# A change to a kernel

A Trainium2 kernel in raw Bass. Each change is traced through the code before it is run; then its result is given, and at the end why.

## The inputs

The reference program's inputs, by name, type and shape:

~~~text
L0_attn_x: float32 [8, 1024, 256]
L0_attn_w_down_q: float32 [128, 256]
L0_attn_w_down_kv: float32 [128, 256]
L0_attn_w_up_q: float32 [1024, 128]
L0_attn_w_up_k: float32 [1024, 128]
L0_attn_w_up_v: float32 [1024, 128]
L0_attn_w_out: float32 [256, 1024]
L0_attn_ln_scale: float32 [256]
L0_attn_ln_bias: float32 [256]
L0_ffn_gate_W: float32 [256, 8]
L0_ffn_W1: float32 [8, 256, 128]
L0_ffn_b1: float32 [8, 128]
L0_ffn_W2: float32 [8, 128, 256]
L0_ffn_b2: float32 [8, 256]
L0_ffn_Ws1: float32 [256, 128]
L0_ffn_bs1: float32 [128]
L0_ffn_Ws2: float32 [128, 256]
L0_ffn_bs2: float32 [256]
L0_ffn_route_scale: float32 []
~~~

## The kernel

This version passes the check below. Parts that the changes do not touch are left out, as marked.

~~~python
import concourse.bass as bass
from concourse import mybir
from contextlib import ExitStack
class Once:
    def __init__(self, eng):
        self.eng, self.seen = eng, {}
    def wait_ge(self, sem, value):
        if self.seen.get(sem.name, 0) < value:
            self.eng.wait_ge(sem, value)
            self.seen[sem.name] = value
class Signal:
    def __init__(self, sem, by=1, begun=0):
        self.sem, self.by, self.at, self.n = sem, by, {}, begun
    def expect(self, keys):
        for key in keys:
            self.n += self.by
            self.at[key if isinstance(key, tuple) else (key,)] = self.n
        return self
    def __call__(self, *key):
        return self.sem, self.at[key]
    def past(self, *key):
        return self.sem, self.at.get(key, 0)
class Banks:
    def __init__(self, n, uses):
        self.of = {use: i % n for i, use in enumerate(uses)}
        self.before = {use: uses[i - n] if i >= n else None for i, use in enumerate(uses)}
def macaron_kernel(nc, a, out):
    fp32, fp32r, bf16 = mybir.dt.float32, mybir.dt.float32r, mybir.dt.bfloat16
    ALU, ACT, AX = mybir.AluOpType, mybir.ActivationFunctionType, mybir.AxisListType
    NB, S, D = 8, 1024, 256
    T = S // 128
    E, H = 8, 128
    NE = E + 1
    G = 2 * E + 1
    GK = 32 + G
    GF0 = 64
    NP = 8
    GP = 2
    NPT = 6
    NAT = 4
    NH = 4
    NX = 3
    EPS = 1e-5
    SCALE = 0.125
    BIG = 3.0e38
    LAG = 3
    AHEAD = 3
    def rows(x, b):
        return x[b * S:(b + 1) * S, :].rearrange("(i p) d -> p i d", p=128)
    x1 = nc.dram_tensor("x1", [NB * S, D], fp32, kind="Internal").ap()
    x2 = nc.dram_tensor("x2", [NB * S, D], fp32, kind="Internal").ap()
    ctx = ExitStack()
    X0 = ctx.enter_context(nc.sbuf_tensor("X0", [128, T, D], fp32))
    Y0 = ctx.enter_context(nc.sbuf_tensor("Y0", [128, T, D], fp32))
    def once():
        return [("stats", i) for i in range(4)] + [("spread", 0), None, None] + [("norm", i) for i in range(4)]
    counts = {}
    def ffn(tag, src, dst, first_done, norms_after):
        with ExitStack() as local:
            def sb(name, shape, dt):
                return local.enter_context(nc.sbuf_tensor(tag + name, shape, dt))
            def sig(name, by=1):
                before = counts.get(name)
                counts[name] = now = Signal(before.sem if before else ctx.enter_context(nc.semaphore("f" + name)), by,
                                            before.n if before else 0)
                return now
# ... lines 67 to 70 left out
            GB = [sb(f"GB{i}", [128, E, 512], fp32) for i in range(2)]
# ... lines 72 to 76 left out
            XB = [X0] + [sb(f"XB{i}", [128, T, D], fp32) for i in range(1, NX)]
            XH = [sb(f"XH{i}", [128, 2, S], fp32r) for i in range(2)]
            XL = [sb(f"XL{i}", [128, 2, S], fp32r) for i in range(2)]
            ST, MV, RS = sb("ST", [128, T, 6], fp32), sb("MV", [128, T, 2], fp32), sb("RS", [128, T], fp32)
            HALF = sb("HALF", [128, T], fp32)
            EG, SC = sb("EG", [128, T * E], fp32), sb("SC", [128, T, E], fp32)
# ... lines 83 to 85 left out
            DN, WA, WB = sb("DN", [128, T], fp32), sb("WA", [128, T], fp32), sb("WB", [128, T], fp32)
            GF = sb("GF", [128, T, E], fp32)
            G2 = sb("G2", [128, T, GF0 + E], fp32r)
            GT = [sb(f"GT{i}", [GK, S], fp32r) for i in range(2)]
            GR = [sb(f"GR{i}", [GF0 + E, S], fp32) for i in range(2)]
            GD = [nc.dram_tensor(f"{tag}GD{i}", [E, S], fp32, kind="Internal").ap() for i in range(2)]
            HB = [sb(f"HB{i}", [128, 512], fp32) for i in range(NH)]
            GF32 = [sb(f"GF32{i}", [128, 512], fp32) for i in range(NH)]
            GH = [sb(f"GH{i}", [128, 512], fp32r) for i in range(NH)]
            GL = [sb(f"GL{i}", [128, 512], fp32r) for i in range(NH)]
            PO = local.enter_context(nc.psum_tensor(tag + "PO", [128, 1024], fp32))
            PS = [local.enter_context(nc.psum_tensor(f"{tag}PS{i}", [128, 512], fp32)) for i in range(2)]
            PM = [local.enter_context(nc.psum_tensor(f"{tag}PM{i}", [128, 512], fp32)) for i in range(4)]
            units = [(b, t, e) for b in range(NB) for t in range(2) for e in range(NE)]
            N = len(units)
            last_unit = {b: 18 * b + 17 for b in range(NB)}
            def prepare(b):
                normed = [s and (s[0], b, 0, s[1]) for s in once()] if b or not first_done else []
                picks = [("pick", b, i) for i in range(8)]
                return (normed + [None] + [("turn", b, t, c) for t in range(2) for c in range(2)] + [None]
                        + [("logit", b, t) for t in range(2)] + [None, ("choose", b)] + picks
                        + [None] * 4 + [("gates", b)])
            def after():
                again = [s and (s[0], NB, r, s[1]) for r in range(2) for s in once()]
                return [None] * (2 * LAG + 2) + [("next", 0), None, None] + again if norms_after else []
# ... lines 111 to 132 left out
            def named(*names):
                return [step for step in order if step[0] in names]
# ... lines 135 to 156 left out
            def gate_ready(n):
                return gated(n) if units[n][2] < E else acted(n)
            wide = Banks(3, [s for s in order if s[0] in ("turn", "up")])
            wides = PS + PM[3:]
            narrow = Banks(3, [u for s in named("logit", "choose", "gates")
                               for u in ([s] if s[0] != "gates" else [s + (0,), s + (1,)])])
            def freed(use):
                if use[0] == "turn":
                    return low(*use[1:])
                if use[0] == "up":
                    return acted(use[1])
                if use[0] == "logit":
                    return logit_out(*use[1:])
                if use[0] == "choose":
                    return sigm(use[1])
                return gate_out(use[1], use[2])
            def tensor(pe):
                def take(ring, use):
                    if ring.before[use]:
                        pe.wait_ge(*freed(ring.before[use]))
                    return ring.of[use]
                for step in order:
# ... lines 179 to 229 left out
                    elif name == "down":
# ... lines 231 to 235 left out
                        for i in range(4):
                            o, tok = PO[:, i * D:(i + 1) * D], slice(i * 128, (i + 1) * 128)
                            if n and e == 0 and i % 2 == 0:
                                before = units[n - 1]
                                pe.wait_ge(*added(before[0], before[1], i // 2))
                            pe.eng.matmul(o, GH[n % NH][:, tok], W2h[:, cols], start=e == 0 and i % 2 == 0, stop=False,
                                          skip_group_check=True)
# ... lines 243 to 246 left out
                        if e == NE - 1:
                            pe.wait_ge(*gate_out(b, 1))
                            for i in range(4):
                                tok = slice(t * 512 + i * 128, t * 512 + (i + 1) * 128)
                                pe.eng.matmul(PO[:, i * D:(i + 1) * D], GT[b % 2][:, tok], b2s[:, :], start=False,
                                              stop=True, skip_group_check=True).then_inc(biased.sem)
            def scalar(act):
                act.wait_ge(*small(5))
                act.wait_ge(*pool_w("zero"))
                act.eng.activation(gWp[:, :, 0:E], gWf[:, :].rearrange("p (c e) -> p c e", c=2), ACT.Copy).then_inc(act_w.sem)
                for step in order:
# ... lines 258 to 266 left out
                    elif name == "turn":
# ... lines 268 to 271 left out
                        act.eng.activation(XH[b % 2][:, c, t * 512:(t + 1) * 512], wides[wide.of[step]][:, :],
                                           ACT.Copy).then_inc(high.sem)
                    elif name == "logit":
                        _, b, t = step
# ... lines 276 to 279 left out
                    elif name == "choose":
                        _, b = step
                        act.wait_ge(*lined(b))
                        act.wait_ge(*picked.past(b - 1))
                        act.eng.activation(EG[:, :], PM[narrow.of[step]][:, 0:T * E], ACT.Exp, scale=-1.0).then_inc(sigm.sem)
                    elif name == "gates":
                        _, b = step
                        for t in range(2):
                            bank, sl = PM[narrow.of[step + (t,)]], slice(t * 512, (t + 1) * 512)
                            act.wait_ge(*gate_t(b, t))
                            if b > 1:
                                act.wait_ge(*biased(b - 2, 1, 3))
                                act.wait_ge(*landed[t](b - 2))
                            act.eng.activation(GR[b % 2][GF0:, sl], bank[GF0:GF0 + E, :], ACT.Copy).then_inc(gate_out.sem)
                            act.eng.activation(GT[b % 2][:, sl], bank[0:GK, :], ACT.Copy).then_inc(gate_out.sem)
                    elif name == "up":
                        n = step[1]
# ... lines 297 to 307 left out
            def vector(dve):
                def then(ins):
                    ins.then_inc(picked.sem)
                    then.done += 1
                    dve.wait_ge(picked.sem, then.done)
                then.done = picked(0)[1] - 26
                def wide_of(x):
                    return x[:, :].unsqueeze(2).broadcast_to([128, T, E])
                descending = desc[:, :].unsqueeze(1).broadcast_to([128, T, E])
                for step in order:
# ... lines 318 to 323 left out
                    elif name in ("stats", "spread", "norm"):
                        _, b, r, i = step
                        X = Y0 if r else X0 if b == NB else XB[b % NX]
# ... lines 327 to 356 left out
                    elif name == "turn":
                        _, b, t, c = step
                        sl = slice(t * 512, (t + 1) * 512)
                        dve.wait_ge(*high(b, t, c))
                        dve.eng.tensor_tensor(XL[b % 2][:, c, sl], wides[wide.of[step]][:, :], XH[b % 2][:, c, sl],
                                              ALU.subtract).then_inc(low.sem)
# ... lines 363 to 402 left out
                    elif name == "gate":
                        n = step[1]
                        b, t, e = units[n]
                        if e < E:
# ... lines 407 to 409 left out
                            dve.eng.tensor_tensor(GF32[n % NH][:, :], HB[n % NH][:, :], GB[t][:, e, :],
                                                  ALU.mult).then_inc(gated.sem)
                    elif name == "down":
                        n = step[1]
# ... lines 414 to 454 left out
            def sync(sp):
                def load(b):
                    sp.wait_ge(*stored[b % NX].past(b - NX))
                    sp.eng.dma_start(XB[b % NX][:, :, :], rows(src, b)).then_inc(loaded[b % NX].sem, 16)
# ... lines 459 to 467 left out
                for step in order:
                    name = step[0]
                    if name == "gates":
                        _, b = step
                        for t in range(2):
# ... lines 473 to 476 left out
                            for e in range(E):
                                sp.wait_ge(*spread[t][e].past(b - 2))
                            sp.eng.dma_start(GD[b % 2][:, sl], GR[b % 2][GF0:GF0 + E, sl]).then_inc(landed[t].sem, 16)
                        for t in range(2):
                            sl = slice(t * 512, (t + 1) * 512)
# ... lines 482 to 504 left out
            def _(eng):
                tensor(Once(eng))
            @block.scalar
            def _(eng):
                scalar(Once(eng))
            @block.vector
            def _(eng):
                vector(Once(eng))
            @block.gpsimd
            def _(eng):
                gpsimd(Once(eng))
            @block.sync
            def _(eng):
                sync(Once(eng))
    def attention(src, dst):
        with ExitStack() as local:
            def sb(name, shape, dt):
                return local.enter_context(nc.sbuf_tensor("at" + name, shape, dt))
            def sig(name, by=1):
                return Signal(ctx.enter_context(nc.semaphore("at" + name)), by)
            WD = [sb("WDq", [128, 2 * 128], fp32), sb("WDkv", [128, 2 * 128], fp32)]
            WU = [sb("WQ", [128, S], fp32), sb("WK", [128, S], fp32)]
            WV, WO = sb("WV", [128, S], fp32), sb("WO", [128, NP * D], fp32)
            COS, SIN = sb("COS", [128, S], fp32), sb("SIN", [128, S], fp32)
            lns = sb("lns", [128, 4], fp32)
            ident, identb, ones = sb("ident", [128, 128], fp32), sb("identb", [128, 128], bf16), sb("ones", [128, 64], fp32)
            XB, Y = [X0, sb("XB1", [128, T, D], fp32)], Y0
            ST, MV, RS = sb("ST", [128, T, 6], fp32), sb("MV", [128, T, 2], fp32), sb("RS", [128, T], fp32)
            HALF = sb("HALF", [128, T], fp32)
            C = [[sb(f"CQ{i}", [128, S], fp32), sb(f"CKV{i}", [128, S], fp32)] for i in range(2)]
            HT = sb("HT", [128, 2, 512], fp32)
            U = sb("U", [128, 2, S], fp32)
            R = [sb(f"R{i}", [128, 512], fp32) for i in range(2)]
            VT = [sb(f"VT{i}", [128, 512], fp32) for i in range(2)]
            QH, QL, KH, KL = ([sb(f"{x}{i}", [128, S], fp32r) for i in range(2)] for x in ("QH", "QL", "KH", "KL"))
            SH, ONE = sb("SH", [128, S], fp32r), sb("ONE", [128, 128], fp32r)
            V = [sb(f"V{i}", [128, T, 128], fp32) for i in range(2)]
            PT = [sb(f"PT{i}", [128, 2, 512], fp32) for i in range(NPT)]
            ACC = [sb(f"ACC{t}", [128, 2, 512], fp32) for t in range(2)]
            RSUM, RQ = sb("RSUM", [128, S], fp32), sb("RQ", [128, 16], fp32)
            RD = [nc.dram_tensor(f"atRD{i}", [2, S], fp32, kind="Internal").ap() for i in range(2)]
            AT = sb("AT", [128, NAT, S], fp32)
            NM, MF = sb("NM", [128, T, 2, 2], fp32), sb("MF", [128, T, 2], fp32)
            MC = sb("MC", [128, T, 2, 64], bf16)
            PO = local.enter_context(nc.psum_tensor("atPO", [128, 512], fp32))
            PS = [local.enter_context(nc.psum_tensor(f"atPS{i}", [128, 2, 512], fp32)) for i in range(2)]
            MX = local.enter_context(nc.psum_tensor("atMX", [128, 2, 512], fp32))
            OT = local.enter_context(nc.psum_tensor("atOT", [128, 512], fp32))
            HI = [slice(0, 64), slice(64, 128)]
            NN = NB * NP
            PER = 8
            begin, early, late, end = {}, {}, {}, {}
            def at(table, m, period, *steps):
                table.setdefault(PER * (m - 1) + period, []).extend(steps)
            TURNS = [(-19, late), (-12, late), (-11, late), (-8, late), (-7, late), (-5, early), (-4, early), (-4, late)]
            for m in range(NN):
                b, p = divmod(m, NP)
                if p == 0:
                    uses = [(name, b, t, i) for t in range(2) for name in ("turn", "latent") for i in range(2)]
                    for (period, table), use in zip(TURNS, uses):
                        at(table if b else early, m, period if b else -4, use)
                    if b:
                        again = [s and (s[0], b, r, s[1]) for r in range(2) for s in once()]
                        for i, step in enumerate(again):
                            at(end, m, -38 + i * 16 // len(again), *([step] if step else []))
                at(early, m, -3, ("raise", m, 0, 0))
                at(early, m, -2, ("raise", m, 1, 0))
                at(end, m, -2, ("rotate", m, 0, 0))
                at(early, m, -1, ("raise", m, 1, 1))
                at(end, m, -1, ("rotate", m, 1, 0))
                at(early, m, 0, ("raise", m, 0, 1))
                at(end, m, 0, ("rotate", m, 1, 1))
                at(early, m, 1, ("value", m, 0))
                at(end, m, 1, ("high", m, 1), ("rotate", m, 0, 1))
                at(early, m, 2, ("value", m, 1))
                at(end, m, 2, ("high", m, 0), ("klow", m), ("qlow", m))
                for t in range(2):
                    at(begin, m, 7 + 4 * t, ("minus", m, t))
                    at(late, m, 7 + 4 * t, ("row", m, t))
                    at(late, m, 14 + 4 * t, ("sum", m, t))
                at(end, m, 18, ("invert", m))
                at(end, m, 19, ("inverse", m), ("broadcast", m))
                at(end, m, 21, ("divide", m, 0), ("divide", m, 1))
                if p % GP == GP - 1:
                    for u, (period, table) in enumerate([(24, late), (25, late), (27, early), (28, early)]):
                        at(table, m, period, ("outward", m, u))
            for i, step in enumerate([("next", 0), None, None] + [s and (s[0], NB, 0, s[1]) for s in once()]):
                at(end, NN - 4, i, *([step] if step else []))
            order = []
            for g in range(-PER * 2, PER * NN + 3 * PER):
                n, r = divmod(g, PER)
                t, pair = r // 4, (2 * (r % 4), 2 * (r % 4) + 1)
                scores = [("score", n, t, j) for j in pair] if 0 <= n < NN else []
                n1, r1 = divmod(g - 1, PER)
                attends = [("attend", n1, r1 // 4, 2 * (r1 % 4) + i) for i in range(2)] if 0 <= n1 < NN else []
                m, q = divmod(g - 3, PER)
                mosts = [("most", m + 1, q, i) for i in range(2)] if 0 <= m + 1 < NN else []
                order += begin.get(g, []) + mosts[:1] + scores + mosts[1:] + early.get(g, []) + attends
                order += [("gather",) + s[1:] for s in attends if s[3]] + late.get(g, []) + end.get(g, [])
            def events(*names):
                return [step[1:] for step in order if step[0] in names]
            SEQ = {(0, 0): 0, (1, 0): 1, (1, 1): 2, (0, 1): 3}
            LAST = {0: (1, 0), 1: (0, 1)}
            heads, halves = [(n,) for n in range(NN)], [(n, t) for n in range(NN) for t in range(2)]
            small, ups, outs = sig("w0", 16).expect(range(4)), sig("w1", 16).expect(range(4)), sig("w2", 16).expect(range(2))
            loaded = [sig(f"ld{i}", 16).expect([(b,) for b in range(i, NB, 2) if b]) for i in range(2)]
            stored = [sig(f"st{i}", 16).expect([(b,) for b in range(i, NB, 2)]) for i in range(2)]
            made = sig("made").expect(range(7))
            stats, means = (sig(x).expect([s[:2] for s in events("spread")]) for x in ("stats", "means"))
            scales = sig("scales", 2).expect([s[:2] for s in events("spread")])
            normed = sig("normed").expect([s[:2] for s in events("norm") if s[2] == 3])
            residue, fetched = sig("residue").expect([(b,) for b in range(1, NB)]), sig("fetched", 16).expect(range(1))
            turned, hidden = (sig(x).expect(events("turn")) for x in ("turned", "hidden"))
            latent, latent_out = (sig(x).expect(events("latent")) for x in ("latent", "latento"))
            raised, raw, cosine = (sig(x).expect(events("raise")) for x in ("raised", "raw", "cosine"))
            swapped = [sig(f"swap{k}", 32).expect([s for s in events("raise") if SEQ[s[1:]] % 2 == k]) for k in range(2)]
            sined, rotated = (sig(x).expect(events("rotate")) for x in ("sined", "rotated"))
            high = sig("high").expect(events("high"))
            qlow, klow = (sig(x).expect(events(x)) for x in ("qlow", "klow"))
            valued, value_out = (sig(x).expect(events("value")) for x in ("valued", "valueo"))
            most, most_out = (sig(x).expect(events("most")) for x in ("most", "mosto"))
            minus = sig("minus", 3).expect(halves)
            row, row_out = sig("row").expect(halves), sig("rowo").expect(halves)
            score, grown = (sig(x).expect(events("score")) for x in ("score", "grown"))
            attended, attend_out = sig("attended").expect(events("attend")), sig("attendo").expect(halves)
            gathered = sig("gathered").expect(events("gather"))
            summed, sum_out = sig("sum").expect(halves), sig("sumo").expect(halves)
            columns, inverse, lines = sig("columns", 32).expect(heads), sig("inverse").expect(heads), sig("lines", 32).expect(heads)
            broadcast = sig("broadcast", 32).expect(heads)
            divided = sig("divided").expect(halves)
            outward, added = (sig(x).expect(events("outward")) for x in ("outward", "added"))
            def group(n):
                return n - n % GP + GP - 1
            def earlier(n, t, j, by):
                k = (2 * n + t) * T + j - by
                return (k // T // 2, k // T % 2, k % T) if k >= 0 else None
            def swap_of(n, i, t):
                at_ = SEQ[i, t]
                before = [x for x, y in SEQ.items() if y == (at_ - 2) % 4][0]
                return at_ % 2, ((n, *before) if at_ >= 2 else (n - 1, *before) if n else None)
            others = [s for s in order if s[0] in ("turn", "latent", "raise", "value", "row", "sum", "outward")]
            other_before = dict(zip(others[1:], others))
            FREED = {"turn": hidden, "latent": latent_out, "raise": cosine, "value": value_out,
                     "row": row_out, "sum": sum_out, "outward": added}
            most_before = {s: before for before, s in zip(events("most"), events("most")[1:])}
            def tensor(pe):
                def free(use):
                    before = other_before.get(use)
                    if before:
                        pe.wait_ge(*FREED[before[0]](*before[1:]))
                for step in order:
                    name = step[0]
                    if name == "turn":
                        _, b, t, c = step
                        free(step)
                        if b:
                            pe.wait_ge(*normed(b, 1))
# ... lines 662 to 666 left out
                    elif name == "latent":
# ... lines 668 to 672 left out
                        ins.then_inc(latent.sem)
                    elif name == "raise":
                        _, n, i, t = step
                        b, p = divmod(n, NP)
                        free(step)
                        pe.wait_ge(*latent_out(b, 1, 1))
                        pe.wait_ge(*ups(3))
                        for c in range(2):
                            ins = pe.eng.matmul(OT[HI[c], :], WU[i][:, p * 128 + 64 * c:p * 128 + 64 * c + 64],
                                                C[b % 2][i][:, t * 512:(t + 1) * 512], start=True, stop=True)
                        ins.then_inc(raised.sem)
                    elif name == "value":
                        _, n, t = step
# ... lines 686 to 689 left out
                        for i in range(4):
                            for c in range(2):
                                tok = (4 * t + i) * 128 + 64 * c
                                ins = pe.eng.matmul(OT[HI[c], i * 128:(i + 1) * 128], C[b % 2][1][:, tok:tok + 64],
                                                    WV[:, p * 128:(p + 1) * 128], start=True, stop=True)
                        ins.then_inc(valued.sem)
                    elif name == "most":
                        _, n, q, t = step
                        if step[1:] in most_before:
                            pe.wait_ge(*most_out(*most_before[step[1:]]))
                        pe.wait_ge(*high(n, 1))
                        pe.wait_ge(*high(n, 0))
                        for h in range(2):
                            ins = pe.eng.matmul(MX[:, h, :], QH[n % 2][HI[h], q * 128:(q + 1) * 128],
                                                KH[n % 2][HI[h], t * 512:(t + 1) * 512], start=True, stop=True)
                        ins.then_inc(most.sem)
                    elif name == "row":
                        _, n, t = step
                        free(step)
                        pe.wait_ge(*minus(n, t))
                        pe.wait_ge(*made(6))
                        for q in range(4):
                            for c in range(2):
                                ins = pe.eng.matmul(OT[HI[c], q * 128:(q + 1) * 128], MC[:, 4 * t + q, c, :],
                                                    identb[:, :], start=True, stop=True)
                        ins.then_inc(row.sem)
                    elif name == "score":
                        _, n, t, j = step
                        sl, keys = slice(t * 512, (t + 1) * 512), slice(j * 128, (j + 1) * 128)
                        bank = PS[j % 2]
                        before = earlier(n, t, j, 2)
                        if before:
                            pe.wait_ge(*grown(*before))
                        pe.wait_ge(*high(n, 1))
                        pe.wait_ge(*high(n, 0))
                        pe.wait_ge(*klow(n))
                        pe.wait_ge(*qlow(n))
                        pe.wait_ge(*row_out(n, t))
                        pairs = ((KL[n % 2][:, keys], QH), (KH[n % 2][:, keys], QL), (KH[n % 2][:, keys], QH), (ONE[:, :], None))
                        for k, (kk, qq) in enumerate(pairs):
                            q = qq[n % 2] if qq else SH
                            for h in range(2):
                                ins = pe.eng.matmul(bank[:, h, :], kk[HI[h], :], q[HI[h], sl], start=k == 0, stop=k == 3)
                        ins.then_inc(score.sem)
                    elif name == "attend":
                        _, n, t, j = step
                        pe.wait_ge(*value_out(n, j // 4))
                        if j == 0 and (n or t):
                            pe.wait_ge(*(attend_out(n, 0) if t else attend_out(n - 1, 1)))
                        pe.wait_ge(*grown(n, t, j))
                        k = (2 * n + t) * T + j
                        for h in range(2):
                            ins = pe.eng.matmul(PO[HI[h], :], V[n % 2][:, j, HI[h]], PT[k % NPT][:, h, :],
                                                start=j == 0, stop=j == T - 1)
                        ins.then_inc(attended.sem)
                    elif name == "sum":
# ... lines 746 to 749 left out
                        for h in range(2):
                            ins = pe.eng.matmul(OT[HI[h], :], ones[:, :], ACC[t][:, h, :], start=True, stop=True)
                        ins.then_inc(summed.sem)
                    elif name == "outward":
# ... lines 754 to 766 left out
            def scalar(act):
                for step in order:
                    name = step[0]
                    if name == "turn":
# ... lines 771 to 775 left out
                        act.eng.activation(HT[:, c, :], OT[:, :], ACT.Identity,
                                           scale=lns[:, c:c + 1], bias=lns[:, 2 + c:3 + c]).then_inc(hidden.sem)
                    elif name == "latent":
                        _, b, t, i = step
# ... lines 780 to 783 left out
                    elif name == "raise":
                        _, n, i, t = step
                        k, before = swap_of(n, i, t)
                        act.wait_ge(*raised(n, i, t))
                        if before:
                            act.wait_ge(*swapped[k](*before))
                        act.eng.activation(R[k][:, :], OT[:, :], ACT.Copy).then_inc(raw.sem)
                    elif name == "high":
                        _, n, i = step
                        act.wait_ge(*rotated(n, i, 0))
                        act.wait_ge(*rotated(n, i, 1))
                        act.wait_ge(*score.past(n - 2, 1, T - 1))
                        act.eng.activation((KH if i else QH)[n % 2][:, :], U[:, i, :], ACT.Copy).then_inc(high.sem)
                    elif name == "value":
                        _, n, t = step
# ... lines 799 to 802 left out
                    elif name == "row":
                        _, n, t = step
                        act.wait_ge(*row(n, t))
                        act.wait_ge(*score.past(n - 1, t, T - 1))
                        act.eng.activation(SH[:, t * 512:(t + 1) * 512], OT[:, :], ACT.Copy).then_inc(row_out.sem)
                    elif name == "score":
                        _, n, t, j = step
                        act.wait_ge(*score(n, t, j))
                        before = earlier(n, t, j, NPT)
                        if before:
                            act.wait_ge(*attended(*before))
                            act.wait_ge(*gathered(before[0], before[1], max(before[2], 1)))
                        k = (2 * n + t) * T + j
                        act.eng.activation(PT[k % NPT][:, :, :], PS[j % 2][:, :, :], ACT.Exp, scale=SCALE).then_inc(grown.sem)
                    elif name == "attend":
                        _, n, t, j = step
                        if j == T - 1:
                            act.wait_ge(*attended(n, t, j))
                            if n >= NAT:
                                act.wait_ge(*outward(group(n - NAT), 3))
# ... lines 823 to 828 left out
            def vector(dve):
                for step in order:
                    name = step[0]
                    if name in ("stats", "spread", "norm"):
                        _, b, r, i = step
                        X = Y if r else X0 if b == NB else XB[b % 2]
# ... lines 835 to 848 left out
                        else:
                            dve.wait_ge(*scales(b, r))
                            dve.wait_ge(*(residue(b) if r else turned(b - 1, 1, 1)))
                            for k in (2 * i, 2 * i + 1):
                                ins = dve.eng.tensor_scalar(Y[:, k, :], X[:, k, :], MV[:, k, 0:1], RS[:, k:k + 1],
                                                            ALU.subtract, ALU.mult)
                            if i == 3:
                                ins.then_inc(normed.sem)
                    elif name == "raise":
                        _, n, i, t = step
                        sl = slice(t * 512, (t + 1) * 512)
                        dve.wait_ge(*raw(n, i, t))
                        dve.wait_ge(*ups(3))
                        dve.wait_ge(*high.past(n - 1, i))
                        dve.wait_ge(*(klow if i else qlow).past(n - 1))
                        dve.eng.tensor_tensor(U[:, i, sl], OT[:, :], COS[:, sl], ALU.mult).then_inc(cosine.sem)
                    elif name == "rotate":
                        _, n, i, t = step
                        sl = slice(t * 512, (t + 1) * 512)
                        k, before = swap_of(n, i, t)
                        dve.wait_ge(*swapped[k](n, i, t))
                        dve.eng.tensor_tensor(VT[k][:, :], VT[k][:, :], SIN[:, sl], ALU.mult).then_inc(sined.sem)
                        dve.wait_ge(*sined(n, i, t))
                        dve.wait_ge(*cosine(n, i, t))
                        dve.eng.tensor_tensor(U[:, i, sl], U[:, i, sl], VT[k][:, :], ALU.add).then_inc(rotated.sem)
                    elif name == "qlow":
                        _, n = step
                        dve.wait_ge(*high(n, 0))
                        dve.wait_ge(*score.past(n - 2, 1, T - 1))
                        dve.eng.tensor_tensor(QL[n % 2][:, :], U[:, 0, :], QH[n % 2][:, :], ALU.subtract).then_inc(qlow.sem)
                    elif name == "most":
                        _, n, q, t = step
                        dve.wait_ge(*most(n, q, t))
                        dve.wait_ge(*minus.past(n - 1, q // 4))
                        dve.eng.tensor_reduce(NM[:, q, t, :], MX[:, :, :], AX.X, ALU.max, negate=True).then_inc(most_out.sem)
                    elif name == "minus":
                        _, n, t = step
                        some = slice(4 * t, 4 * t + 4)
                        dve.wait_ge(*most_out(n, 4 * t + 3, 1))
                        dve.wait_ge(*row.past(n - 1, t))
                        dve.wait_ge(*made(6))
                        dve.eng.tensor_tensor(MF[:, some, :], NM[:, some, 0, :], NM[:, some, 1, :], ALU.min).then_inc(minus.sem)
                        dve.wait_ge(minus.sem, minus(n, t)[1] - 2)
                        dve.eng.tensor_copy(MC[:, some, :, 0], MF[:, some, :]).then_inc(minus.sem)
# ... lines 893 to 898 left out
                    elif name == "divide":
# ... lines 900 to 902 left out
                        dve.wait_ge(*attend_out(n, t))
                        dve.eng.tensor_tensor(o, o, RSUM[:, t * 512:(t + 1) * 512], ALU.mult).then_inc(divided.sem)
                    elif name == "outward":
                        _, n, u = step
# ... lines 907 to 914 left out
            def gpsimd(pool):
# ... lines 916 to 926 left out
                for step in order:
                    name = step[0]
                    if name == "spread":
# ... lines 930 to 932 left out
                        pool.wait_ge(scales.sem, scales(b, r)[1] - 1)
                        pool.eng.tensor_tensor(RS[:, :], RS[:, :], HALF[:, :], ALU.pow).then_inc(scales.sem)
                        if r:
                            X = XB[b % 2]
                            pool.wait_ge(*normed(b, 0))
                            pool.eng.tensor_tensor(X[:, :, :], X[:, :, :], Y[:, :, :], ALU.add).then_inc(residue.sem)
                    elif name == "klow":
                        _, n = step
                        pool.wait_ge(*high(n, 1))
                        pool.wait_ge(*score.past(n - 2, 1, T - 1))
                        pool.eng.tensor_tensor(KL[n % 2][:, :], U[:, 1, :], KH[n % 2][:, :], ALU.subtract).then_inc(klow.sem)
                    elif name == "gather":
                        _, n, t, j = step
                        k = (2 * n + t) * T + j
                        pool.wait_ge(*grown(n, t, j))
                        pool.wait_ge(*summed.past(n - 1, t))
                        if j > 1:
                            pool.wait_ge(*gathered(n, t, j - 1))
                        begun = PT[(k - 1) % NPT] if j == 1 else ACC[t]
                        pool.eng.tensor_tensor(ACC[t][:, :, :], begun[:, :, :], PT[k % NPT][:, :, :], ALU.add).then_inc(gathered.sem)
            def sync(sp):
                def load(b):
                    sp.wait_ge(*stored[b % 2].past(b - 2))
                    sp.eng.dma_start(XB[b % 2][:, :, :], rows(src, b)).then_inc(loaded[b % 2].sem, 16)
                for x, name in ((ident, "ident"), (lns, "ln"), (WD[0], "wdq"), (WD[1], "wdkv")):
                    sp.eng.dma_start(x[:, :], a[name]).then_inc(small.sem, 16)
                for x, name in ((WU[0], "wq"), (WU[1], "wk"), (COS, "cos"), (SIN, "sin")):
                    sp.eng.dma_start(x[:, :], a[name]).then_inc(ups.sem, 16)
                for x, name in ((WV, "wv"), (WO, "wo")):
                    sp.eng.dma_start(x[:, :], a[name]).then_inc(outs.sem, 16)
                load(1)
                for step in order:
                    name = step[0]
                    if name == "raise":
                        _, n, i, t = step
                        k, before = swap_of(n, i, t)
                        sp.wait_ge(*raw(n, i, t))
                        if before:
                            sp.wait_ge(*rotated(*before))
                        for x in range(2):
                            sp.eng.dma_start(VT[k][1 - x:128:2, :], R[k][x:128:2, :]).then_inc(swapped[k].sem, 16)
                    elif name == "invert":
                        _, n = step
                        sp.wait_ge(*sum_out(n, 1))
                        for h in range(2):
                            line = RSUM[64 * h:64 * h + 1, :].rearrange("o (p i) -> o p i", i=16)
                            sp.eng.dma_start(RQ[HI[h], :], line).then_inc(columns.sem, 16)
                    elif name == "inverse":
                        _, n = step
                        sp.wait_ge(*inverse(n))
                        sp.wait_ge(*broadcast.past(n - 2))
                        for h in range(2):
                            line = RD[n % 2][h:h + 1, :].rearrange("o (p i) -> (o p) i", i=16)
                            sp.eng.dma_start(line, RQ[HI[h], :]).then_inc(lines.sem, 16)
                    elif name == "broadcast":
                        _, n = step
                        sp.wait_ge(*lines(n))
                        for h in range(2):
                            sp.eng.dma_start(RSUM[HI[h], :], RD[n % 2][h:h + 1, :].broadcast_to([64, S])).then_inc(broadcast.sem, 16)
                    elif name == "outward":
                        _, n, u = step
# ... lines 994 to 1009 left out
def _tables(np):
    inv = 1.0 / 10000.0 ** (np.arange(0, 64, 2, dtype=np.float32) / 64)
    freqs = np.outer(np.arange(1024, dtype=np.float32), inv)
    cos = np.concatenate([np.cos(freqs), np.cos(freqs)], -1)[:, ::2]
    sin = np.concatenate([np.sin(freqs), np.sin(freqs)], -1)[:, ::2]
    dim = np.arange(128) % 64 // 2
    sign = np.where(np.arange(128) % 2 == 0, -1.0, 1.0).astype(np.float32)
    return cos[:, dim].T.astype(np.float32), (sin[:, dim].T * sign[:, None]).astype(np.float32)
def kernel(**inputs):
# ... lines 1019 to 1027 left out
    def chunks(w):
        return w.reshape(-1, 128, w.shape[1]).transpose(1, 0, 2).reshape(128, -1)
# ... lines 1030 to 1056 left out
    for name, x in arrays.items():
        x = np.ascontiguousarray(x)
        maps["in_" + name] = x
        args[name] = nc.dram_tensor("in_" + name, x.shape, _mybir.dt.from_np(x.dtype), kind="ExternalInput").ap()
    out = nc.dram_tensor("out_0", (8192, 256), _mybir.dt.float32, kind="ExternalOutput").ap()
# ... lines 1062 to 1065 left out
~~~

## The check

Each version is built for the chip and then run in the instruction-level simulator with its race detector on. The run must end, and the outputs must be finite and agree with the reference within bounds. A version can fail by a data race, a semaphore race, a deadlock, NaN or inf, wrong values, a read of memory that it has not written, or a refusal by the build. The simulator fills memory that was never written with NaN and refuses most reads of bytes that still belong to an earlier tile.

## Change 1, to the kernel above

~~~diff
--- before.py
+++ after.py
@@ -547,8 +547,7 @@
             NM, MF = sb("NM", [128, T, 2, 2], fp32), sb("MF", [128, T, 2], fp32)
             MC = sb("MC", [128, T, 2, 64], bf16)
             PO = local.enter_context(nc.psum_tensor("atPO", [128, 512], fp32))
-            PS = [local.enter_context(nc.psum_tensor(f"atPS{i}", [128, 2, 512], fp32)) for i in range(2)]
-            MX = local.enter_context(nc.psum_tensor("atMX", [128, 2, 512], fp32))
+            PS = [local.enter_context(nc.psum_tensor(f"atPS{i}", [128, 2, 512], fp32)) for i in range(3)]
             OT = local.enter_context(nc.psum_tensor("atOT", [128, 512], fp32))
             HI = [slice(0, 64), slice(64, 128)]
             NN = NB * NP
@@ -556,28 +555,26 @@
             begin, early, late, end = {}, {}, {}, {}
             def at(table, m, period, *steps):
                 table.setdefault(PER * (m - 1) + period, []).extend(steps)
-            TURNS = [(-19, late), (-12, late), (-11, late), (-8, late), (-7, late), (-5, early), (-4, early), (-4, late)]
+            TURNS = [(-20, late), (-19, late), (-12, late), (-11, late), (-8, early), (-8, late), (-7, late), (-5, early)]
             for m in range(NN):
                 b, p = divmod(m, NP)
                 if p == 0:
                     uses = [(name, b, t, i) for t in range(2) for name in ("turn", "latent") for i in range(2)]
                     for (period, table), use in zip(TURNS, uses):
-                        at(table if b else early, m, period if b else -4, use)
+                        at(table if b else early, m, period if b else -5, use)
                     if b:
                         again = [s and (s[0], b, r, s[1]) for r in range(2) for s in once()]
                         for i, step in enumerate(again):
-                            at(end, m, -38 + i * 16 // len(again), *([step] if step else []))
-                at(early, m, -3, ("raise", m, 0, 0))
-                at(early, m, -2, ("raise", m, 1, 0))
-                at(end, m, -2, ("rotate", m, 0, 0))
-                at(early, m, -1, ("raise", m, 1, 1))
-                at(end, m, -1, ("rotate", m, 1, 0))
-                at(early, m, 0, ("raise", m, 0, 1))
-                at(end, m, 0, ("rotate", m, 1, 1))
+                            at(end, m, -40 + i * 16 // len(again), *([step] if step else []))
+                for k, (i, t) in enumerate(((0, 0), (1, 0), (1, 1), (0, 1))):
+                    at(early, m, k - 4, ("raise", m, i, t))
+                    at(begin, m, k - 3, ("sine", m, i, t))
+                    at(end, m, k - 3, ("rotate", m, i, t))
+                at(end, m, 0, ("high", m, 1))
+                at(end, m, 1, ("high", m, 0), ("klow", m))
                 at(early, m, 1, ("value", m, 0))
-                at(end, m, 1, ("high", m, 1), ("rotate", m, 0, 1))
                 at(early, m, 2, ("value", m, 1))
-                at(end, m, 2, ("high", m, 0), ("klow", m), ("qlow", m))
+                at(end, m, 2, ("qlow", m))
                 for t in range(2):
                     at(begin, m, 7 + 4 * t, ("minus", m, t))
                     at(late, m, 7 + 4 * t, ("row", m, t))
@@ -586,7 +583,7 @@
                 at(end, m, 19, ("inverse", m), ("broadcast", m))
                 at(end, m, 21, ("divide", m, 0), ("divide", m, 1))
                 if p % GP == GP - 1:
-                    for u, (period, table) in enumerate([(24, late), (25, late), (27, early), (28, early)]):
+                    for u, (period, table) in enumerate([(24, early), (24, late), (25, late), (27, early)]):
                         at(table, m, period, ("outward", m, u))
             for i, step in enumerate([("next", 0), None, None] + [s and (s[0], NB, 0, s[1]) for s in once()]):
                 at(end, NN - 4, i, *([step] if step else []))
@@ -599,7 +596,7 @@
                 attends = [("attend", n1, r1 // 4, 2 * (r1 % 4) + i) for i in range(2)] if 0 <= n1 < NN else []
                 m, q = divmod(g - 3, PER)
                 mosts = [("most", m + 1, q, i) for i in range(2)] if 0 <= m + 1 < NN else []
-                order += begin.get(g, []) + mosts[:1] + scores + mosts[1:] + early.get(g, []) + attends
+                order += begin.get(g, []) + scores + mosts + early.get(g, []) + attends
                 order += [("gather",) + s[1:] for s in attends if s[3]] + late.get(g, []) + end.get(g, [])
             def events(*names):
                 return [step[1:] for step in order if step[0] in names]
@@ -646,12 +643,19 @@
             other_before = dict(zip(others[1:], others))
             FREED = {"turn": hidden, "latent": latent_out, "raise": cosine, "value": value_out,
                      "row": row_out, "sum": sum_out, "outward": added}
-            most_before = {s: before for before, s in zip(events("most"), events("most")[1:])}
+            ring = Banks(3, [s for s in order if s[0] in ("score", "most")])
             def tensor(pe):
                 def free(use):
                     before = other_before.get(use)
                     if before:
                         pe.wait_ge(*FREED[before[0]](*before[1:]))
+                        if before[0] == "raise":
+                            pe.wait_ge(*raw(*before[1:]))
+                def take(use):
+                    before = ring.before[use]
+                    if before:
+                        pe.wait_ge(*(grown if before[0] == "score" else most_out)(*before[1:]))
+                    return PS[ring.of[use]]
                 for step in order:
                     name = step[0]
                     if name == "turn":
@@ -695,12 +699,11 @@
                         ins.then_inc(valued.sem)
                     elif name == "most":
                         _, n, q, t = step
-                        if step[1:] in most_before:
-                            pe.wait_ge(*most_out(*most_before[step[1:]]))
+                        bank = take(step)
                         pe.wait_ge(*high(n, 1))
                         pe.wait_ge(*high(n, 0))
                         for h in range(2):
-                            ins = pe.eng.matmul(MX[:, h, :], QH[n % 2][HI[h], q * 128:(q + 1) * 128],
+                            ins = pe.eng.matmul(bank[:, h, :], QH[n % 2][HI[h], q * 128:(q + 1) * 128],
                                                 KH[n % 2][HI[h], t * 512:(t + 1) * 512], start=True, stop=True)
                         ins.then_inc(most.sem)
                     elif name == "row":
@@ -716,10 +719,7 @@
                     elif name == "score":
                         _, n, t, j = step
                         sl, keys = slice(t * 512, (t + 1) * 512), slice(j * 128, (j + 1) * 128)
-                        bank = PS[j % 2]
-                        before = earlier(n, t, j, 2)
-                        if before:
-                            pe.wait_ge(*grown(*before))
+                        bank = take(step)
                         pe.wait_ge(*high(n, 1))
                         pe.wait_ge(*high(n, 0))
                         pe.wait_ge(*klow(n))
@@ -813,7 +813,7 @@
                             act.wait_ge(*attended(*before))
                             act.wait_ge(*gathered(before[0], before[1], max(before[2], 1)))
                         k = (2 * n + t) * T + j
-                        act.eng.activation(PT[k % NPT][:, :, :], PS[j % 2][:, :, :], ACT.Exp, scale=SCALE).then_inc(grown.sem)
+                        act.eng.activation(PT[k % NPT][:, :, :], PS[ring.of[step]][:, :, :], ACT.Exp, scale=SCALE).then_inc(grown.sem)
                     elif name == "attend":
                         _, n, t, j = step
                         if j == T - 1:
@@ -857,7 +857,7 @@
                     elif name == "raise":
                         _, n, i, t = step
                         sl = slice(t * 512, (t + 1) * 512)
-                        dve.wait_ge(*raw(n, i, t))
+                        dve.wait_ge(*raised(n, i, t))
                         dve.wait_ge(*ups(3))
                         dve.wait_ge(*high.past(n - 1, i))
                         dve.wait_ge(*(klow if i else qlow).past(n - 1))
@@ -866,8 +866,6 @@
                         _, n, i, t = step
                         sl = slice(t * 512, (t + 1) * 512)
                         k, before = swap_of(n, i, t)
-                        dve.wait_ge(*swapped[k](n, i, t))
-                        dve.eng.tensor_tensor(VT[k][:, :], VT[k][:, :], SIN[:, sl], ALU.mult).then_inc(sined.sem)
                         dve.wait_ge(*sined(n, i, t))
                         dve.wait_ge(*cosine(n, i, t))
                         dve.eng.tensor_tensor(U[:, i, sl], U[:, i, sl], VT[k][:, :], ALU.add).then_inc(rotated.sem)
@@ -880,7 +878,7 @@
                         _, n, q, t = step
                         dve.wait_ge(*most(n, q, t))
                         dve.wait_ge(*minus.past(n - 1, q // 4))
-                        dve.eng.tensor_reduce(NM[:, q, t, :], MX[:, :, :], AX.X, ALU.max, negate=True).then_inc(most_out.sem)
+                        dve.eng.tensor_reduce(NM[:, q, t, :], PS[ring.of[step]][:, :, :], AX.X, ALU.max, negate=True).then_inc(most_out.sem)
                     elif name == "minus":
                         _, n, t = step
                         some = slice(4 * t, 4 * t + 4)
@@ -936,6 +934,12 @@
                             X = XB[b % 2]
                             pool.wait_ge(*normed(b, 0))
                             pool.eng.tensor_tensor(X[:, :, :], X[:, :, :], Y[:, :, :], ALU.add).then_inc(residue.sem)
+                    elif name == "sine":
+                        _, n, i, t = step
+                        k, before = swap_of(n, i, t)
+                        pool.wait_ge(*ups(3))
+                        pool.wait_ge(*swapped[k](n, i, t))
+                        pool.eng.tensor_tensor(VT[k][:, :], VT[k][:, :], SIN[:, t * 512:(t + 1) * 512], ALU.mult).then_inc(sined.sem)
                     elif name == "klow":
                         _, n = step
                         pool.wait_ge(*high(n, 1))
~~~

### Trace

1. Hunks in order.
 - PSUM: `MX` goes, `PS` grows from 2 to 3 tensors of `[128, 2, 512]` fp32.
 - `TURNS`, the `again` offset, the `raise`/`rotate`/`high`/`klow` periods and the `outward` periods move; a step `("sine", m, i, t)` appears in `begin`.
 - `order` puts both `scores` before both `mosts`.
 - `ring = Banks(3, ...)` replaces `most_before`; `free` adds a wait on `raw` after a raise; `take` is new.
 - PE `most` and `score` use `take(step)`; ACT `score` and DVE `most` read `PS[ring.of[step]]`.
 - DVE `raise` waits `raised` in place of `raw`.
 - DVE `rotate` loses the `swapped` wait and the `SIN` multiply; GpSimd gains them under `sine`.

2. PSUM space. Each `PS` is 2*512*4 = 4096 bytes, two banks. Three make six; `PO` and `OT` are 2048 bytes each. Six plus two is eight banks, the same total as 2+2+1+1. It fits exactly.

3. Does the ring of 3 protect each bank pair? In a full period the uses run s0 s1 m0 m1, then s2 s3 m2 m3. Slots are 0 1 2 0, then 1 2 0 1. m1 waits `grown` of s0; s2 waits `grown` of s1; s3 waits `most_out` of m0; m2 waits `most_out` of m1; m3 waits `grown` of s2. Each predecessor is the last user of that slot and the wait is on its reader. The prologue has only mosts (n=0 from g=-5) and the tail only scores; `Banks` indexes the actual list, so slots stay right. ACT and DVE take the slot from the same `ring.of`. The tuples `("score", n, t, j)` and `("most", n, q, t)` are unique keys. Closed by `pe.wait_ge(*(grown if before[0] == "score" else most_out)(*before[1:]))`.

4. Can the ring deadlock? m1 needs `grown(s0)`. ACT for s0 needs `attended` and `gathered` six scores back, three periods earlier, both already ahead in `order`. The printed waits point backwards in `order` or to the same step, and every engine walks that one list.

5. Rotation schedule. For m the raises (0,0), (1,0), (1,1), (0,1) stand at periods -4, -3, -2, -1; sine and rotate at -3, -2, -1, 0. This matches `SEQ`, so `swap_of` alternates k = 0, 1, 0, 1. For m=0 the first raise is at g = -8-4 = -12, above the start -16; the turns and latents stand at g=-13, before it. For m=63 the last outward is at 8*62+27 = 523, below 536.

6. `sined` counts `events("rotate")`, while GpSimd increments in `sine` order. Both follow the same k sequence, and m+1 begins at period 4 or later of m, after rotate at 0. The counts agree.

7. `VT` ownership. The DMAs fill `VT[k]` after `rotated(*before)`; GpSimd waits `swapped[k](n, i, t)` at the full 32; DVE waits `sined`, then adds. DVE's lost `swapped` wait is covered through GpSimd. `SIN` is covered by `pool.wait_ge(*ups(3))`, value 64. Both operands and the output are fp32 SBUF, which GpSimd may access. In-place work stays on each core's own partitions.

8. Does `U` get overwritten early? Cosine at period -4 waits `high.past(n - 1, i)` and the matching low part. Those stand at m-1's periods 0, 1 and 2, that is -8, -7 and -6 of m. Ordered.

9. `KH`/`QH` reuse: `high(n, 1)` at period 0 waits `score.past(n - 2, 1, T - 1)`, whose step lies at period -1. Those scores waited for `klow` and `qlow` of n-2, so all readers of the old halves are finished. Mosts of n begin at period 3, after both highs at 0 and 1.

10. Moved turns and outwards. The turn/latent sequence remains increasing: -20, -19, -12, -11, -8 early, -8 late, -7, -5. The last latent precedes raise at -4. The norms run from -40 to -25, before the turn at -20. The previous user of that X ends its outwards at -72+27 = -45, before -40. Outward at 24 follows `divide` at 21. Parts of the outward, latent and load handlers are left out; nothing is concluded from them.

11. `OT` reuse after a raise. Formerly cosine waited for `raw`, so `cosine` stood for both readers. Now `free` waits both `cosine` and `raw` when `before[0] == "raise"`. The next PE write into `OT` therefore cannot overtake either reader.

12. Are those two readers ordered with each other? ACT: `act.wait_ge(*raised(n, i, t))`, perhaps `swapped`, then `activation(R[k][:, :], OT[:, :], ...)`. DVE: `dve.wait_ge(*raised(n, i, t))`, `ups(3)`, the past high and low, then `tensor_tensor(U[:, i, sl], OT[:, :], COS[:, sl], ...)`. Before, `raw` put DVE after ACT. Now neither engine waits on the other.

13. First trip, n=0, (0,0): `before` is None, and `high.past`, `qlow.past` are 0. Both engines start once `raised` reaches 1, provided `ups` is at 64. A middle trip, n=20, (1,0): ACT waits for a swap whose rotate is already past, DVE for n=19's high and klow, also past. Again both are released by the same `raised` increment. The last, n=63, has the same shape.

14. Same bank? `OT` is one `[128, 512]` fp32 tensor: 2048 bytes, one bank, and both instructions read all 128 partitions, hence all four quadrants. The Trainium skill's PSUM page says two engines on one bank and quadrant at once raise `PSUM_COLLISION`, ScalarE read with VectorE read included, and that colliding reads mostly return wrong data. It asks for a semaphore guard by bank and quadrant. Two reads make no ordinary data hazard, but here they are an unguarded bank conflict.

15. Could another wait order them? `free` holds only PE. The sync `raw` wait leads to `swapped`, then `sined`, which reaches DVE only at `rotate`, after the cosine multiply. ACT meets `rotated` only at `high`. No chain separates the two reads.

16. Weighing. Ring, rotation split, buffer reuse and order all close. What remains is the ACT and DVE read of `OT`, unordered in all 256 raises and released by one increment. The forecast is a PSUM bank conflict, reported as a race. The doubt is whether the check counts two reads in one bank as a conflict; if it does not, the printed lines show no other fault.

Verdict before the run: it fails with a data race (chance of passing: 40 in 100).

### Result

The version failed with a data race.

~~~text
PsumBankConflict: PSUM bank conflict (core 0): DVE READ(atOT) and the earlier Activation READ(atOT) both use PSUM bank 7, partitions 0-31, and nothing orders them: the earlier instruction is Activation instruction #389 and engine DVE is only synchronized with Activation instructions through #388.
Prior Instruction I-26790 : ACT Activation wait:S[atraised]>=1 out=[dt.float32@atR0_set:[[512, 128], [1, 512]]] in=[dt.float32@atOT_set:[[512, 128], [1, 512]], 0, 1, 0] func=ActivationFunctionType.Copy  update:S[atraw]++1
Current Instruction I-32619 : DVE TensorTensor wait:S[atw1]>=64 out=[dt.float32@atU_set:[[2048, 128], [1, 512]]] in=[dt.float32@atOT_set:[[512, 128], [1, 512]], dt.float32@atCOS_set:[[1024, 128], [1, 512]]] op=AluOpType.mult  update:S[atcosine]++1
~~~

## Trying a fix

Steps 12 to 14 found this. Activation instruction #389, waiting `atraised` at 1, reads `atOT`; DVE's `atcosine` multiply, synchronized only through #388, reads the same bank 7. `dve.wait_ge(*raised(n, i, t))` set it off. DVE must wait for `raw`, as ACT's copy feeds the swap.

~~~diff
--- before.py
+++ after.py
@@ -858,5 +858,5 @@
                         _, n, i, t = step
                         sl = slice(t * 512, (t + 1) * 512)
-                        dve.wait_ge(*raised(n, i, t))
+                        dve.wait_ge(*raw(n, i, t))
                         dve.wait_ge(*ups(3))
                         dve.wait_ge(*high.past(n - 1, i))
~~~

`raw` is raised by the `OT` copy itself, so the cosine multiply comes after it in every raise, and `raised` is implied. ACT's copy waits only for an older swap, whose rotate stands earlier in `order`, so no cycle forms. The extra `raw` wait in `free` becomes redundant but harmless. The ring, `sine` and all counts stay as traced. The risk left is a second fault in left-out handlers around the moved turns and outwards. Chance of passing: 88 in 100.

The patched version passed the check.

The run confirms that the restored wait orders the two `OT` reads and that nothing behind them trips the check; the patched version was not run on a chip. It cures the fault and gives up the overlap of ACT's copy with DVE's multiply. The `raw` wait in `free` is left, implied by `cosine`. The forecast's "waits only for an older swap" is false: the copy also has `act.wait_ge(*raised(n, i, t))`.

## Why change 1 failed

Before the change, `dve.wait_ge(*raw(n, i, t))` kept the two readers apart: ACT increments `raw` on the copy itself, so the multiply came second.

The rule is on the Trainium skill's PSUM page: different engines must not access one bank and quadrant at the same time, ScalarE read with VectorE read included. A run on the chip would go wrong where the reads overlap.

The trace in hindsight. The forecast before the run was right. Steps 12 to 15 decided it, and they hold.

One sum is false: step 2 writes the old PSUM total as 2+2+1+1, which is six; the old layout was 4+2+1+1, and the eight banks stand. The other recounts come out as written: 64 for `ups(3)`, norms from -40 to -25, the last outward at 523 below 536, and 64*4 = 256 raises.

The doubt in step 16, whether two reads of one bank count as a conflict, is settled by the message: they do. The patched version keeps the ring, the `sine` split and the moved periods, and its pass agrees with steps 3 to 10 as far as the check goes. Step 10 left the unseen handlers open and rested nothing on them.

To carry over. When a change moves a PSUM reader's wait from another reader's completion to the producer's, check whether the old wait was also keeping two engines out of one bank and quadrant. Read against read between ScalarE and VectorE still needs an order there.
